# Gated low-rank FFN, causal attention with Winograd products, then FFN again

A Trainium2 kernel in raw Bass, and a series of changes to it. Each change is traced through the code, then its result is given.

The kernel normalises 1024 tokens, applies a routed low-rank feed-forward layer, runs attention over 16 pairs of heads, and applies the feed-forward layer once more. Query, key and value projections use seven block products each (M1 to M7), accumulated in PSUM banks such as `acc[g]` and `yz`. Most matrix products split each operand into a high and a low float32r part and issue three matmuls through `mm3`. PE runs the products, ACT rounds high parts, DVE forms low parts and adds the output tiles into `x`, and Pool prepares weights and forms some low parts too. Every engine has its own instruction stream, and counted semaphores such as `kx_ready`, `fill_ready` and `fill_done` order the streams.

## The inputs

The reference program's inputs, by name, type and shape:

~~~text
L0_attn_hidden_states: float32 [4, 256, 512]
L0_attn_wq: float32 [512, 6144]
L0_attn_wkv: float32 [512, 8256]
L0_attn_wo: float32 [4096, 512]
L0_ffn_A: float32 [64, 16, 512]
L0_ffn_B: float32 [64, 512, 16]
L0_ffn_Wr: float32 [64, 512]
~~~

## The kernel

This version passes the check below. Parts that the changes do not touch are left out, as marked.

~~~python
from contextlib import ExitStack
import concourse.bass as bass
from concourse import mybir
F32 = mybir.dt.float32
F32R = mybir.dt.float32r
ALU = mybir.AluOpType
ACT = mybir.ActivationFunctionType
P = 128
D = 512
KD = D // P
TOKENS = 1024
NT = TOKENS // P
SEQ = 256
HALF = TOKENS // 2
TH = NT // 2
HEADS = 32
DH = 128
PAIRS = HEADS // 2
EXPERTS = 64
RANK = 16
TOPK = 16
KR = EXPERTS * RANK
NR = KR // P
UPW = EXPERTS + KR
WARM = 10
DC = 4
CHUNKS = ((0, 384), (384, 768), (768, UPW))
HEAD = (0, 1, 1, 0)
# ... lines 29 to 31 left out
KIND = {"q": 0, "k": 1}
GROUPS = 4
VOPS = 7
V_WEIGHT = (A11, A12, S2, S3, A22, S1, S4)
V_TOKEN = (B11, B21, T2, T3, N4, T1, B22)
V_ACC = (0, 2, 5, 6)
V_FIRST = (0, 1, 3)
V_BLOCKS = ((0, 0), (1, 0), (1, 1), (0, 1))
SLOTS = 3
EPS = 1e-5
SCALE = float(128 + 64) ** -0.5
MASKED = -1e30
TAKEN = -3.0e38
BIG = 3.0e38
def build_macaron(nc, x_in, up_w, down_w, wqk, wv, wo, out):
    ctx = ExitStack()
    with ctx:
# ... lines 49 to 134 left out
        keep_v = nc.dram_tensor("keep_v", [PAIRS, 2, 2, P, 2 * 2 * DH], F32, kind="Internal").ap()
        keep_vraw = nc.dram_tensor("keep_vraw", [PAIRS, 2, 2, P, 2 * DH], F32, kind="Internal").ap()
# ... lines 137 to 144 left out
        keep_up = [nc.dram_tensor(f"keep_up{i}", [P, KD * UPW], F32, kind="Internal").ap() for i in range(2)]
        keep_down = [nc.dram_tensor(f"keep_down{i}", [P, NR * D], F32, kind="Internal").ap() for i in range(2)]
        bank = [ctx.enter_context(nc.psum_tensor(f"bank{i}", [P, 512], F32)) for i in range(8)]
# ... lines 148 to 151 left out
        names = """x0_loaded x1_loaded xr_loaded up0_loaded up1_loaded up2_loaded up3_loaded
# ... lines 153 to 164 left out
            wo_hi_s wo_split w_sum_s wq_hi_s wk_hi_s wpro_hi wq_split wk_split
            qx_ready kx_ready qy_ready ky_ready q_snap k_snap q_sum k_sum
            scores_ready smax_ready exp_done rinv_ready p_ready pT_ready pT_hi_done pT_split
            q_hi_done q_split q22_split k_hi_done k_split k22_split
            fill_ready fill_done av_ready av_hi_done av_split""".split()
        s = {n: ctx.enter_context(nc.semaphore(n)) for n in names}
        up_loaded = [s[f"up{k}_loaded"] for k in range(KD)]
        down_loaded = [s[f"down{c}_loaded"] for c in range(DC)]
        def down_chunk(tensor, c):
            return tensor[:, c * NR // DC:(c + 1) * NR // DC, :].rearrange("p k n -> p (k n)")
# ... lines 175 to 179 left out
        def mm3(dst, a_hi, a_lo, b_hi, b_lo, first, last, onto=False):
            nc.tensor.matmul(dst, a_hi, b_lo, start=first, stop=False, skip_group_check=onto)
            nc.tensor.matmul(dst, a_lo, b_hi, start=False, stop=False, skip_group_check=onto)
            return nc.tensor.matmul(dst, a_hi, b_hi, start=False, stop=last, skip_group_check=onto)
# ... lines 184 to 197 left out
        def pe_ffn_up(pe, n, used=None, again=False):
            u_hi, u_lo = (upT2_hi, upT2_lo) if again else (upT_hi, upT_lo)
            pe.wait_ge(s["xT_split"], n + 1)
            for c, (a, b) in enumerate(CHUNKS):
                if used is not None and c < 2:
                    pe.wait_ge(s["fill_done"], used - 1 + c)
                for k in range(KD):
# ... lines 205 to 207 left out
        def pe_ffn_gated_transpose(pe, n):
            for i in range(NR):
                c = next(c for c, (a, b) in enumerate(CHUNKS) if EXPERTS + (i + 1) * P <= b)
                if i == 0 or c != before:
                    pe.wait_ge(s["hg_ready"], 3 * n + c + 1)
                before = c
# ... lines 214 to 217 left out
        def pe_ffn_down(pe, n, dst=fb, first=False, last_tile=False, again=False):
            d_hi, d_lo = (downT2_hi, downT2_lo) if again else (downT_hi, downT_lo)
            if not first and not last_tile:
                pe.wait_ge(s["combined"], n)
            for i in range(NR):
                if first and i % 2 == 0:
                    pe.wait_ge(s["down_split"], i // 2 + 1)
                if i % 4 == 0:
# ... lines 226 to 236 left out
        def product(g, dst, w, c, onto):
            for k in range(2):
                mm = mm3(dst[:, :], w_hi[g][:, w, k * P:(k + 1) * P], w_lo[g][:, w, k * P:(k + 1) * P],
                         xc_hi[:, c, k, :], xc_lo[:, c, k, :], k == 0 and not onto, k == 1, onto)
            return mm
        def pe_m1(pe, g, p):
            pe.wait_ge(s[f"w{g}_split"], 2 * p + 1)
            if not isinstance(p, int) or p > 0:
                pe.wait_ge(s[f"{g}_split"], 3 * p)
            product(g, acc[g], A11, B11, False).then_inc(s[f"{g}x_ready"], 1)
        def pe_m2(pe, g, p):
            if g == "k":
                pe.wait_ge(s["q_split"], 3 * p + (2 if not isinstance(p, int) or p > 0 else 1))
            elif not isinstance(p, int) or p > 0:
                pe.wait_ge(s["k_split"], 3 * p - 1)
            product(g, yz, A12, B21, False).then_inc(s[f"{g}y_ready"], 1)
        def pe_m6(pe, g, p):
            pe.wait_ge(s[f"{g}_snap"], 3 * p + 1)
            product(g, acc[g], S2, T2, True).then_inc(s[f"{g}x_ready"], 1)
# ... lines 256 to 261 left out
        def pe_m4(pe, g, p):
            pe.wait_ge(s[f"{g}_snap"], 3 * p + 3)
            product(g, yz, A22, N4, True).then_inc(s[f"{g}y_ready"], 1)
        def pe_m5(pe, g, p):
            pe.wait_ge(s[f"{g}_snap"], 3 * p + 2)
            product(g, acc[g], S1, T1, True).then_inc(s[f"{g}x_ready"], 1)
        def pe_m3(pe, g, p):
            pe.wait_ge(s[f"w{g}_split"], 2 * p + 2)
            pe.wait_ge(s[f"{g}_sum"], 3 * p + 3)
            product(g, acc[g], S4, B22, True).then_inc(s[f"{g}x_ready"], 1)
        def v_bank(i, c):
            return vacc[c] if i in V_ACC else vyz[c]
        def v_ready(i):
            return "vx_ready" if i in V_ACC else "vy_ready"
        def v_count(g, i, c):
            if i in V_ACC:
                return 4 * TH * g + TH * V_ACC.index(i) + c + 1
            return 3 * TH * g + TH * (1, 3, 4).index(i) + c + 1
        def low_count(g, block, c):
            return 8 * g + 2 * block + c // 2 + 1
        def sum_count(g, block, c):
            return 12 * g + 4 * block + c + 1
        def pe_v(pe, g, i, c):
            n = VOPS * g + i
            if c == 0:
                pe.wait_ge(s["v_weight_split"], n + 1)
            if i == 0 and g > 0:
                if c % 2 == 0:
                    pe.wait_ge(s["v_low"], low_count(g - 1, 3, c))
                else:
                    pe.wait_ge(s["v_raw12"], 2 * (g - 1) + c // 2 + 1)
            elif i == 1 and g > 0:
                if c % 2 == 0:
                    pe.wait_ge(s["v_low"], low_count(g - 1, 2, c))
# ... lines 296 to 313 left out
            for k in range(2):
                mm = mm3(v_bank(i, c)[:, :], xc_hi[:, V_TOKEN[i], k, cols], xc_lo[:, V_TOKEN[i], k, cols],
                         w[:, 0, k, :], w[:, 1, k, :], k == 0 and not onto, k == 1, onto)
            mm.then_inc(s[v_ready(i)], 1)
        def pe_output(pe, p, t):
            if t >= 2 or not isinstance(p, int) or p > 0:
                pe.wait_ge(s["fill_done"], 8 * p + t - 1)
            for h in range(2):
                last = mm3(fp[t % 2][:, :], attT_hi[:, h, t * P:(t + 1) * P],
                           attT_lo[:, h, t * P:(t + 1) * P], wo_hi[:, h, :], wo_lo[:, h, :],
                           h == 0, h == 1)
            last.then_inc(s["fill_ready"], 1)
# ... lines 326 to 337 left out
        def pe_prob_transpose(pe, u):
            for b in range(2):
                pe.wait_ge(s["p_ready"], 4 * u + 2 * b + 2)
                for i in range(3):
                    last = nc.tensor.transpose(sp[b][:, i * P:(i + 1) * P],
                                               prob[:, b, i * P:(i + 1) * P], ident[:])
                last.then_inc(s["pT_ready"], 1)
        def pe_attend(pe, p, j):
            u = 4 * p + j
            head, half = HEAD[j], j // 2
            if not (isinstance(p, int) and p == 0 and j == 0):
                pe.wait_ge(s["av_split"], u)
            if j == 0:
                pe.wait_ge(s["v0_loaded"], 64 * p + 64)
            elif j == 2:
                pe.wait_ge(s["v1_loaded"], 64 * p + 64)
            cols = slice(head * DH, (head + 1) * DH)
            for b in range(2):
                pe.wait_ge(s["pT_split"], 2 * u + b + 1)
                mm3(pv[:, b * SEQ:(b + 1) * SEQ], v[:, half, b, 0, cols], v[:, half, b, 1, cols],
                    pT_hi[:, b, :], pT_lo[:, b, :], True, False)
                last = nc.tensor.matmul(pv[:, b * SEQ + P:(b + 1) * SEQ], v_raw[:, half, b, cols],
                                        pT_raw[:, b, :], start=False, stop=True)
            last.then_inc(s["av_ready"], 1)
        def out_tiles(p, j):
            return (p, (0, 1)) if j == 3 else (p - 1, (2 * j + 2, 2 * j + 3))
        def pe_pair(pe, p, first=False, final=False):
            for j in range(4):
                u = 4 * p + j
                po, (ta, tb_) = out_tiles(p, j)
                out = not first or j == 3
                if not final:
                    if j == 0:
                        pe_m1(pe, "q", p + 1)
                        pe_m2(pe, "q", p + 1)
                    elif j == 1:
                        pe_m4(pe, "q", p + 1)
                        pe_m1(pe, "k", p + 1)
                    elif j == 2:
                        pe_m5(pe, "q", p + 1)
                        pe_m7(pe, "k", p + 1)
                    else:
                        pe_m3(pe, "q", p + 1)
                        pe_m5(pe, "k", p + 1)
                if out:
                    if j == 3:
                        pe.wait_ge(s["wo_split"], p + 1)
                    if j in (1, 3):
                        pe.wait_ge(s["av_split"], 4 * po + (4 if j == 1 else 2))
                    pe_output(pe, po, ta)
                pe_prob_transpose(pe, u)
                if not final:
                    if j == 0:
                        pe_m6(pe, "q", p + 1)
                        pe_m7(pe, "q", p + 1)
                    elif j == 1:
                        pe_m2(pe, "k", p + 1)
                        pe_m6(pe, "k", p + 1)
                    elif j == 2:
                        pe_m4(pe, "k", p + 1)
                    else:
                        pe_m3(pe, "k", p + 1)
                if out:
                    pe_output(pe, po, tb_)
                if j < 3:
                    pe.wait_ge(s["pT_split"], 2 * u + 2)
                    pe_scores(pe, p, j + 1)
                elif not final:
                    pe.wait_ge(s["pT_split"], 2 * u + 2)
                    pe_scores(pe, p + 1, 0)
                pe_attend(pe, p, j)
        def act_copy(dst, src):
            return nc.scalar.copy(dst, src)
        def act_down_hi(act, c):
            act.wait_ge(down_loaded[c], 16)
            act_copy(down_chunk(downT_hi, c), down_chunk(downT_raw, c)).then_inc(s["down_hi"], 1)
        def act_ffn_transposed(act, n):
            act.wait_ge(s["xT_ready"], n + 1)
            act_copy(xT_hi[:, :, :].rearrange("p k t -> p (k t)"), tb[:, :]).then_inc(s["xT_hi_done"], 1)
        def act_gated_transposed(act, n):
            for i in range(2):
                act.wait_ge(s["hT_ready"], 2 * n + i + 1)
                act_copy(hT_hi[:, 4 * i:4 * i + 4, :].rearrange("p k t -> p (k t)"),
                         eb[i][:, :]).then_inc(s["hT_hi_done"], 1)
        def act_gate_exp(act, n):
            act.wait_ge(s["negm_ready"], n + 1)
            nc.scalar.activation(gexp[:, :], scs[:, :], ACT.Exp, bias=negm[:, :],
                                 scale=1.0).then_inc(s["gexp_ready"], 1)
        def act_att_transposed(act, t):
            act.wait_ge(s["xaT_ready"], t + 1)
            act_copy(xc_hi[:, B11:B21 + 1, :, bass.ds(t * P, P)].rearrange("p i k t -> p (i k) t"),
                     lb[:, :].rearrange("p (k t) -> p k t", k=KD)).then_inc(s["xaT_hi_done"], 1)
        def act_att_transposed_half1(act, t, src=lb):
            cols = slice((t - TH) * P, (t - TH + 1) * P)
            act.wait_ge(s["xaT_ready"], t + 1)
            act_copy(half1_raw[:, :, :, cols].rearrange("p i k t -> p (i k) t"),
                     src[:, :].rearrange("p (k t) -> p k t", k=KD))
            act_copy(xc_hi[:, B12:B22 + 1, :, cols].rearrange("p i k t -> p (i k) t"),
# ... lines 436 to 449 left out
        def first_blocks(t):
            return t.rearrange("p (b i t) -> p b i t", b=2, i=2)[:, :, 0, :]
        def to_split(t, g):
            return t.rearrange("p (b i t) -> p b i t", b=2, i=2)[:, :, 1, :] if g == "q" else t
        def unit_tile(t, g, i):
            return t[g][:, i, :].rearrange("p (b t) -> p b t", b=2) if g == "q" else t[g][:, i, :]
        def act_rounded(g, i, src):
            act_copy(raw[g][:, i, :].rearrange("p (b t) -> p b t", b=2), first_blocks(src))
            act_copy(unit_tile(hi, g, i), to_split(src, g)).then_inc(s[f"{g}_hi_done"], 1)
        def act_snap1(act, g, p):
            act.wait_ge(s[f"{g}x_ready"], 4 * p + 1)
            if g == "k":
                act.wait_ge(s["q_sum"], 3 * p + 1)
            elif not isinstance(p, int) or p > 0:
                act.wait_ge(s["k_sum"], 3 * p - 2)
            act_copy(s1[:, :], acc[g][:, :]).then_inc(s[f"{g}_snap"], 1)
        def act_snap2(act, g, p):
            act.wait_ge(s[f"{g}x_ready"], 4 * p + 2)
            if g == "k":
                act.wait_ge(s["q_sum"], 3 * p + 2)
            elif not isinstance(p, int) or p > 0:
                act.wait_ge(s["k_sum"], 3 * p - 1)
            act_copy(s2[:, :], acc[g][:, :]).then_inc(s[f"{g}_snap"], 1)
        def act_snap7(act, g, p):
            act.wait_ge(s[f"{g}y_ready"], 3 * p + 2)
            if not isinstance(p, int) or p > 0:
                act.wait_ge(s[f"{g}22_split"], p)
            act_copy(s7[g][:, :], yz[:, :]).then_inc(s[f"{g}_snap"], 1)
        def act_c11(act, g, p):
            act.wait_ge(s[f"{g}_sum"], 3 * p + 1)
            act_rounded(g, 0, yz[:, :])
        def act_c21(act, g, p):
            act.wait_ge(s[f"{g}_sum"], 3 * p + 2)
            act_rounded(g, 1, yz[:, :])
        def act_c22(act, g, p):
            act.wait_ge(s[f"{g}_sum"], 3 * p + 3)
            act_rounded(g, 2, s7[g][:, :])
        def act_c12(act, g, p):
            act.wait_ge(s[f"{g}x_ready"], 4 * p + 4)
            act_rounded(g, 3, acc[g][:, :])
        def out_high(block, c, part):
            return out_hl[block % 2][:, c // 2, :, part, :]
        def out_plain(block, c):
            return out_raw[block % 2][:, c // 2, :, :]
        def v_src(block, c):
            return (vacc[c] if block == 3 else vyz[c])[:, :].rearrange("p (h n) -> p h n", h=2)
        def wait_stored(eng, g, block, c):
            uses = 2 * g + block // 2
            if uses > 0:
                eng.wait_ge(s[f"stored{block % 2}_{c}"], 32 * uses)
# ... lines 500 to 511 left out
        def act_v_snap(act, g, i, c):
            name, dst = {0: ("v_snap1", vs17), 2: ("v_snap2", vs2), 3: ("v_snap7", vs17)}[i]
            act.wait_ge(s[v_ready(i)], v_count(g, i, c))
            if i == 0 and g > 0:
                act.wait_ge(s["v_sum"], sum_count(g - 1, 2, c))
            elif i == 2 and g > 0:
                act.wait_ge(s["v_sum"], sum_count(g - 1, 1, c))
            elif i == 3:
# ... lines 520 to 528 left out
        def act_v_plain(act, g, c):
            act.wait_ge(s["vx_ready"], v_count(g, 6, c))
            wait_stored(act, g, 3, c)
            act_copy(out_plain(3, c), v_src(3, c)).then_inc(s["v_raw12"], 1)
# ... lines 533 to 538 left out
            def weight(i):
                if VOPS * g + i < VOPS * GROUPS:
                    act_v_weight(act, VOPS * g + i)
# ... lines 542 to 567 left out
        def act_attended(act, p, j):
            u = 4 * p + j
            head, half = HEAD[j], j // 2
            act.wait_ge(s["av_ready"], u + 1)
            if not isinstance(p, int) or p > 0:
                act.wait_ge(s["fill_ready"], 8 * p + (-4, -4, 0, 0)[j])
            act_copy(attT_hi[:, head, half * HALF:(half + 1) * HALF], pv[:, :]).then_inc(s["av_hi_done"], 1)
        def act_pair(act, p, first=False, final=False):
            for j in range(4):
                u = 4 * p + j
                if not (first and j == 0):
                    act_exp(act, u, 0)
                    act_attended(act, p if j else p - 1, (j - 1) % 4)
                    act_exp(act, u, 1)
                if not final:
                    if j == 0:
                        act_snap1(act, "q", p + 1)
# ... lines 585 to 594 left out
                act_prob_transposed(act, u)
                if not final:
                    if j == 0:
                        act_snap2(act, "q", p + 1)
# ... lines 599 to 604 left out
                    else:
                        act_c12(act, "k", p + 1)
            if final:
                act_attended(act, p, 3)
        def lo(dst, src, hi):
            return nc.vector.tensor_tensor(dst, src, hi.bitcast(F32), ALU.subtract)
        def dve_stats(dve, n, which, src):
            stats, var = (s["stats_a"], s["var_a"]) if which == 0 else (s["stats_b"], s["var_b"])
            nc.vector.bn_stats(st[which][:, :], src).then_inc(stats, 1)
            wait_alone(dve, stats, n + 1)
            nc.vector.bn_aggr(mv[which][:, :], st[which][:, :]).then_inc(var, 1)
        def dve_normalise(dve, n, which, src):
            dst, root, done = ((xn, s["rstd_a"], s["xn_ready"]) if which == 0
                               else (xa, s["rstd_b"], s["xa_ready"]))
            dve.wait_ge(root, n + 1)
            nc.vector.tensor_scalar(dst[:, :], src, mv[which][:, 0:1], rstd[which][:, :],
                                    ALU.subtract, ALU.mult).then_inc(done, 1)
# ... lines 622 to 636 left out
            def f32(tile, i):
                return tile[:, i, :, cols].bitcast(F32)
# ... lines 639 to 688 left out
        def dve_gate_inverse(dve, n):
            if not isinstance(n, int) or n > 0:
                dve.wait_ge(s["combined"], n)
            nc.vector.reciprocal(ginv[:, :], gsum[:, :]).then_inc(s["ginv_ready"], 1)
# ... lines 693 to 698 left out
        def xt(t):
            return x[:, bass.ds(t, 1), :].rearrange("p o d -> p (o d)")
        def dve_softmax_max(dve, u):
            for b in range(2):
                wait_alone(dve, s["scores_ready"], 2 * u + b + 1)
                for i, (a, e) in enumerate(((0, P), (P, 3 * P))):
                    c = 2 * b + i
                    nc.vector.tensor_tensor_reduce(
                        out=sp[b][:, a:e], in0=sp[b][:, a:e], in1=mask[:, a:e], scale=-SCALE,
                        scalar=BIG, op0=ALU.add, op1=ALU.min,
                        accum_out=nmax[:, c:c + 1]).then_inc(s["smax_ready"], 1)
# ... lines 710 to 718 left out
        def dve_low(dve, g, p, i, src):
            dve.wait_ge(s[f"{g}_hi_done"], 4 * p + i + 1)
            lo(unit_tile(lo_t, g, i), to_split(src, g), unit_tile(hi, g, i)).then_inc(s[f"{g}_split"], 1)
# ... lines 722 to 725 left out
        def dve_c11(dve, g, p):
            dve_c11_sum(dve, g, p)
            dve_low(dve, g, p, 0, yz[:, :])
# ... lines 729 to 732 left out
        def dve_c21(dve, g, p):
            dve_c21_sum(dve, g, p)
            dve_low(dve, g, p, 1, yz[:, :])
# ... lines 736 to 739 left out
        def dve_c12(dve, g, p):
            dve_low(dve, g, p, 3, acc[g][:, :])
# ... lines 742 to 753 left out
        def dve_v_low(dve, g, block, c):
            dve.wait_ge(s["v_hi_done"], low_count(g, block, c))
            lo(out_high(block, c, 1), v_src(block, c), out_high(block, c, 0)).then_inc(s["v_low"], 1)
# ... lines 757 to 763 left out
        def dve_v_group(dve, g):
# ... lines 765 to 769 left out
            dve_v_low(dve, g, 3, 2)
        def dve_output(dve, p, t):
            dve.wait_ge(s["fill_ready"], 8 * p + t + 1)
            nc.vector.tensor_tensor(x[:, t, :], fp[t % 2][:, :], x[:, t, :], ALU.add).then_inc(s["fill_done"], 1)
        def dve_prob_transposed(dve, u):
            for b in range(2):
                dve.wait_ge(s["pT_hi_done"], 2 * u + b + 1)
                lo(pT_lo[:, b, :], sp[b][:, 0:2 * P], pT_hi[:, b, :]).then_inc(s["pT_split"], 1)
        def dve_attended(dve, p, j):
            u = 4 * p + j
            head, half = HEAD[j], j // 2
            cols = slice(half * HALF, (half + 1) * HALF)
            dve.wait_ge(s["av_hi_done"], u + 1)
            lo(attT_lo[:, head, cols], pv[:, :], attT_hi[:, head, cols]).then_inc(s["av_split"], 1)
        def dve_pair(dve, p, first=False, final=False):
            for j in range(4):
                u = 4 * p + j
                po, (ta, tb_) = out_tiles(p, j)
                out = not first or j == 3
                if not (first and j == 0):
                    dve_normalise_probs(dve, u, 0)
                    dve_attended(dve, p if j else p - 1, (j - 1) % 4)
                    if j == 1 and not final:
                        dve_c21_sum(dve, "q", p + 1)
                    dve_normalise_probs(dve, u, 1)
                elif j == 1 and not final:
                    dve_c21_sum(dve, "q", p + 1)
                if not final:
                    if j == 0:
                        dve_c11(dve, "q", p + 1)
                    elif j == 1:
                        dve_low(dve, "q", p + 1, 1, yz[:, :])
                    elif j == 2:
                        dve_c22(dve, "q", p + 1)
                    else:
                        dve_c22(dve, "k", p + 1)
                        dve_c12(dve, "q", p + 1)
                if out:
                    dve_output(dve, po, ta)
                dve_prob_transposed(dve, u)
                if not final:
                    if j == 1:
                        dve_c11(dve, "k", p + 1)
                    elif j == 2:
                        dve_c21(dve, "k", p + 1)
                    elif j == 3:
                        dve_c12(dve, "k", p + 1)
                if out:
                    dve_output(dve, po, tb_)
                if final and j == 3:
                    dve.wait_ge(s["fill_done"], 8 * p + 1)
                    dve_stats(dve, NT, 0, x[:, 0, :])
                    dve_normalise(dve, NT, 0, x[:, 0, :])
                else:
                    dve_softmax_max(dve, u + 1)
            if final:
                dve_attended(dve, p, 3)
        def pool_rstd(pool, n, which):
            var, vareps, done = ((s["var_a"], s["vareps_a"], s["rstd_a"]) if which == 0
                                 else (s["var_b"], s["vareps_b"], s["rstd_b"]))
            wait_alone(pool, var, n + 1)
            nc.gpsimd.tensor_scalar(ve[which][:, :], mv[which][:, 1:2], EPS, 1.0, ALU.add,
                                    ALU.mult).then_inc(vareps, 1)
            pool.wait_ge(vareps, n + 1)
            nc.gpsimd.tensor_tensor(rstd[which][:, :], ve[which][:, :], half_neg[:, :],
                                    ALU.pow).then_inc(done, 1)
        def pool_split(pool, hi, lo_, raw, hi_done, hi_count, done):
            nc.gpsimd.tensor_copy(hi, raw).then_inc(hi_done, 1)
            pool.wait_ge(hi_done, hi_count)
            nc.gpsimd.tensor_tensor(lo_, raw, hi.bitcast(F32), ALU.subtract).then_inc(done, 1)
        def pool_wo(pool, p):
            pool_split(pool, wo_hi[:, :, :].rearrange("p k n -> p (k n)"),
                       wo_lo[:, :, :].rearrange("p k n -> p (k n)"), stage_wo[:, :],
                       s["wo_hi_s"], p + 1, s["wo_split"])
        def pool_w_operands(pool, g, p):
            i = 2 * p + KIND[g]
            pool.wait_ge(s["w_loaded"], 16 * (i + 1))
            n = 4 * i
            def add(out, a, b, op, after):
                if after:
                    pool.wait_ge(s["w_sum_s"], n + after)
                nc.gpsimd.tensor_tensor(stage_w[:, out, :], stage_w[:, a, :], stage_w[:, b, :],
                                        op).then_inc(s["w_sum_s"], 1)
            add(S1, A21, A22, ALU.add, 0)
            add(S3, A11, A21, ALU.subtract, 0)
            add(S2, S1, A11, ALU.subtract, 1)
            add(S4, A12, S2, ALU.subtract, 3)
        def pool_w_split(pool, g, p, part):
            a, b = ((0, S4), (S4, S4 + 1))[part]
            if part == 0:
                wait_alone(pool, s["w_sum_s"], 4 * (2 * p + KIND[g]) + 3)
            else:
                wait_alone(pool, s["w_sum_s"], 4 * (2 * p + KIND[g]) + 4)
            if not isinstance(p, int) or p > 0:
                wait_alone(pool, s[f"{g}x_ready"], 4 * p - 1 + part)
            pool_split(pool, w_hi[g][:, a:b, :].rearrange("p i n -> p (i n)"),
                       w_lo[g][:, a:b, :].rearrange("p i n -> p (i n)"),
                       stage_w[:, a:b, :].rearrange("p i n -> p (i n)"),
                       s[f"w{g}_hi_s"], 2 * p + part, s[f"w{g}_split"])
        V_SUMS = ((S1, A21, A22, ALU.add, 0), (S2, S1, A11, ALU.subtract, 1),
                  (S3, A11, A21, ALU.subtract, 0), (S4, A12, S2, ALU.subtract, 2))
        def pool_v_sum(pool, g, n, slices=1):
            t = stage_v[min(g, 1)]
            dst, a, b, op, after = V_SUMS[n]
            pool.wait_ge(s["stage_v_loaded"], 16 * (g + 1))
            if after:
                pool.wait_ge(s["v_weight_sum"], 4 * g + after)
            step = 2 // slices
            for k in range(0, 2, step):
                last = nc.gpsimd.tensor_tensor(t[:, dst, k:k + step, :], t[:, a, k:k + step, :],
                                               t[:, b, k:k + step, :], op)
            last.then_inc(s["v_weight_sum"], 1)
        def pool_v_weight(pool, n):
            g, i = n // VOPS, n % VOPS
            pool.wait_ge(s["v_weight_hi"], n + 1)
            r = ring[n % SLOTS]
            nc.gpsimd.tensor_tensor(r[:, 1, :, :], stage_v[min(g, 1)][:, V_WEIGHT[i], :, :],
                                    r[:, 0, :, :].bitcast(F32), ALU.subtract).then_inc(s["v_weight_split"], 1)
        def pool_v_first(pool, n):
            r, t = ring[n], stage_v[0]
            if n == 0:
                pool.wait_ge(s["stage_v_loaded"], 16)
            else:
                pool.wait_ge(s["up_ready"], 3 * NT)
                pool.wait_ge(s["kept"], 64)
            nc.gpsimd.tensor_copy(r[:, 0, :, :], t[:, V_WEIGHT[n], :, :]).then_inc(s["v_weight_hi"], 1)
            pool.wait_ge(s["v_weight_hi"], n + 1)
            for k in range(2):
                last = nc.gpsimd.tensor_tensor(r[:, 1, k, :], t[:, V_WEIGHT[n], k, :],
                                               r[:, 0, k, :].bitcast(F32), ALU.subtract)
            last.then_inc(s["v_weight_split"], 1)
        def pool_w_first(pool, g, n):
            a = 2 * n
            if n == 0:
                wait_alone(pool, s["w_sum_s"], 4 * KIND[g] + 3)
            nc.gpsimd.tensor_copy(w_hi[g][:, a:a + 2, :].rearrange("p i n -> p (i n)"),
                                  stage_w[:, a:a + 2, :].rearrange("p i n -> p (i n)")).then_inc(s["wpro_hi"], 1)
            pool.wait_ge(s["wpro_hi"], 3 * KIND[g] + n + 1)
            last = nc.gpsimd.tensor_tensor(w_lo[g][:, a:a + 2, :].rearrange("p i n -> p (i n)"),
                                           stage_w[:, a:a + 2, :].rearrange("p i n -> p (i n)"),
                                           w_hi[g][:, a:a + 2, :].rearrange("p i n -> p (i n)").bitcast(F32),
                                           ALU.subtract)
            if n == 2:
                last.then_inc(s[f"w{g}_split"], 1)
        def pool_v_phase(pool):
            for g in range(GROUPS):
                first_w = {1: "q", 2: "k"}.get(g)
                for j in range(VOPS):
                    if VOPS * g + j == 1:
                        pool.wait_ge(s["comb_split"], TH)
                    if VOPS * g + j + 2 < VOPS * GROUPS:
                        pool_v_weight(pool, VOPS * g + j + 2)
                    if g + 1 < GROUPS:
                        if j == 5:
                            pool_v_sum(pool, g + 1, 0)
                            pool_v_sum(pool, g + 1, 1)
                        elif j == 6:
                            pool_v_sum(pool, g + 1, 2)
                    if g > 0 and j == 0:
                        pool_v_sum(pool, g, 3)
                    if first_w:
                        if j == 1:
                            pool_w_operands(pool, first_w, 0)
                        elif 2 <= j <= 4:
                            pool_w_first(pool, first_w, j - 2)
                        elif j == 6:
                            pool_w_split(pool, first_w, 0, 1)
        def pool_c22(pool, g, p):
            pool.wait_ge(s[f"{g}_hi_done"], 4 * p + 3)
            nc.gpsimd.tensor_tensor(unit_tile(lo_t, g, 2), to_split(s7[g][:, :], g),
                                    unit_tile(hi, g, 2).bitcast(F32), ALU.subtract).then_inc(s[f"{g}22_split"], 1)
        def pool_w(pool, g, p):
            pool_w_operands(pool, g, p)
            pool_w_split(pool, g, p, 0)
            pool_w_split(pool, g, p, 1)
        def pool_pair(pool, p, first=False, last_w=False, final=False):
            if not final:
                pool_w(pool, "k", p + 1)
            if not (final or last_w):
                pool_w_operands(pool, "q", p + 2)
                pool_w_split(pool, "q", p + 2, 0)
            if not first:
                wait_alone(pool, s["fill_ready"], 8 * p)
            wait_alone(pool, s["wo_loaded"], 16 * (p + 1))
            pool_wo(pool, p)
            if final:
                return
            pool_c22(pool, "q", p + 1)
            if not last_w:
                pool_w_split(pool, "q", p + 2, 1)
            pool_c22(pool, "k", p + 1)
        def load_wo(sp_, p):
            sp_.dma_start(stage_wo[:, :], wo[bass.ds(p, 1), :, :].rearrange("o p n -> (o p) n")).then_inc(s["wo_loaded"], 16)
# ... lines 963 to 968 left out
        def load_stage_v(sp_, g):
            sp_.dma_start(stage_v[min(g, 1)][:, 0:4, :, :].rearrange("p i k n -> p (i k n)"),
                          wv[g]).then_inc(s["stage_v_loaded"], 16)
# ... lines 972 to 987 left out
        def load_w(sp_, g, p):
            i = 2 * p + KIND[g]
            sp_.dma_start(stage_w[:, 0:4, :].rearrange("p i n -> p (i n)"),
                          wqk[bass.ds(i, 1), :, :].rearrange("o p n -> (o p) n")).then_inc(s["w_loaded"], 16)
        def load_pair(sp_, p, last_w=False, final=False):
            if not final:
                sp_.wait_ge(s["wq_split"], 2 * p + 4)
                load_w(sp_, "k", p + 1)
            if not isinstance(p, int) or p > 0:
                sp_.wait_ge(s["av_ready"], 4 * p)
                load_v(sp_, p, 1)
            if not (final or last_w):
                sp_.wait_ge(s["wk_split"], 2 * p + 4)
                load_w(sp_, "q", p + 2)
            if not final:
                sp_.wait_ge(s["av_ready"], 4 * p + 2)
                load_v(sp_, p + 1, 0)
# ... lines 1005 to 1008 left out
        def _(sync):
# ... lines 1010 to 1050 left out
            load_pair(sync, PAIRS - 2, last_w=True)
            load_pair(sync, PAIRS - 1, final=True)
            sync.wait_ge(s["kx_ready"], 4 * PAIRS)
            for i, t in enumerate((upT2_hi, upT2_lo)):
# ... lines 1055 to 1062 left out
        def _(pool):
# ... lines 1064 to 1070 left out
            nc.gpsimd.affine_select(out=ident[:, :], in_=ident[:, :], compare_op=ALU.not_equal, fill=1.0,
                                    base=0, pattern=[[-1, P]], channel_multiplier=1).then_inc(s["consts_ready"], 1)
            for c in (0, 2 * P):
                nc.gpsimd.affine_select(out=mask[:, c:c + P], in_=mask[:, c:c + P], compare_op=ALU.is_ge,
                                        fill=MASKED, base=0, pattern=[[-1, P]],
                                        channel_multiplier=1).then_inc(s["consts_ready"], 1)
            pool_rstd(pool, 1, 0)
            for c in range(DC):
                pool.wait_ge(s["down_hi"], c + 1)
                nc.gpsimd.tensor_tensor(down_chunk(downT_lo, c), down_chunk(downT_raw, c),
                                        down_chunk(downT_hi, c).bitcast(F32),
                                        ALU.subtract).then_inc(s["down_split"], 1)
            pool.wait_ge(s["up_split"], KD)
            pool_rstd(pool, 2, 0)
            pool_rstd(pool, 0, 1)
            pool_rstd(pool, 3, 0)
            pool_v_sum(pool, 0, 0, slices=2)
            pool_rstd(pool, 1, 1)
            pool_rstd(pool, 4, 0)
            pool_v_sum(pool, 0, 1, slices=2)
            pool_v_sum(pool, 0, 2, slices=2)
            pool_rstd(pool, 2, 1)
            pool_rstd(pool, 5, 0)
            pool_v_sum(pool, 0, 3, slices=2)
            pool_rstd(pool, 3, 1)
            pool_rstd(pool, 6, 0)
            pool_v_first(pool, 0)
            pool_rstd(pool, 4, 1)
            pool_rstd(pool, 7, 0)
            pool_rstd(pool, 5, 1)
            pool_v_first(pool, 1)
            pool_rstd(pool, 6, 1)
            pool_rstd(pool, 7, 1)
            pool_v_phase(pool)
            pool_w_operands(pool, "q", 1)
            pool.wait_ge(s["qy_ready"], 3)
            pool_w_split(pool, "q", 1, 0)
            pool_c22(pool, "q", 0)
            pool_w_split(pool, "q", 1, 1)
            pool_c22(pool, "k", 0)
            for c in range(TH):
                pool.wait_ge(s[f"stored0_{c}"], 32 * 2 * GROUPS)
            pool.wait_ge(s["ky_ready"], 3)
            pool_pair(pool, 0, first=True)
            with pool.Fori(1, PAIRS - 2) as p:
                pool_pair(pool, p)
            pool_pair(pool, PAIRS - 2, last_w=True)
            pool_pair(pool, PAIRS - 1, final=True)
            with pool.Fori(0, NT) as t:
                pool_rstd(pool, t + NT, 0)
        @block.tensor
        def _(pe):
            pe.wait_ge(s["warm_zeroed"], 1)
            for _ in range(WARM):
                nc.tensor.matmul(lb[:, 0:P], xa[:, 0:P], xa[:, 0:P], start=True, stop=True)
            pe.wait_ge(s["consts_ready"], 1)
            pe_ffn_transpose(pe, 0)
            pe_ffn_up_first(pe)
            pe_ffn_transpose(pe, 1)
            pe_ffn_gated_transpose(pe, 0)
            pe_ffn_up(pe, 1)
            pe_ffn_transpose(pe, 2)
            pe_ffn_down(pe, 0, first=True)
            pe_ffn_gated_transpose(pe, 1)
            pe_ffn_up(pe, 2)
            pe_ffn_transpose(pe, 3)
            pe_att_transpose(pe, 0, first=True)
            pe_ffn_down(pe, 1)
            with pe.Fori(3, NT - 1) as t:
                pe_ffn_gated_transpose(pe, t - 1)
                pe_ffn_up(pe, t)
                pe_ffn_transpose(pe, t + 1)
                pe_att_transpose(pe, t - 2)
                pe_ffn_down(pe, t - 1)
            pe_ffn_gated_transpose(pe, NT - 2)
            pe_ffn_up(pe, NT - 1)
            pe_att_transpose(pe, NT - 3)
            pe_ffn_down(pe, NT - 2)
# ... lines 1149 to 1163 left out
            for g in range(GROUPS):
                for i in range(2 if g == 0 else 0, VOPS):
                    for c in range(TH):
                        if g == 0 and i == 2:
                            pe.wait_ge(s["comb_split"], c + 1)
                        pe_v(pe, g, i, c)
# ... lines 1170 to 1188 left out
            with pe.Fori(1, PAIRS - 1) as p:
                pe_pair(pe, p)
            pe_pair(pe, PAIRS - 1, final=True)
            pe_ffn_transpose(pe, NT)
            pe.wait_ge(s["av_split"], 4 * PAIRS)
            for t in range(2, NT):
                pe_output(pe, PAIRS - 1, t)
            pe.wait_ge(s["upagain_loaded"], 32)
            pe_ffn_up(pe, NT, used=8 * PAIRS, again=True)
# ... lines 1198 to 1210 left out
        def _(act):
# ... lines 1212 to 1275 left out
            with act.Fori(1, PAIRS - 1) as p:
                act_pair(act, p)
            act_pair(act, PAIRS - 1, final=True)
            act_ffn_transposed(act, NT)
            act_gate_exp(act, NT)
# ... lines 1281 to 1289 left out
        def _(dve):
            dve.wait_ge(s["x0_loaded"], 16)
            dve_stats(dve, 0, 0, x[:, 0, :])
            dve_normalise(dve, 0, 0, x[:, 0, :])
            for k in range(KD):
                dve.wait_ge(s["up_hi"], k + 1)
# ... lines 1296 to 1302 left out
            def step(t, n, att=True, last=False, early=False, stats=True, half1=False, combined=None):
                if not last and stats:
                    dve_stats(dve, n + 1, 0, xt(t + 1))
                if not early:
# ... lines 1307 to 1310 left out
                if not last:
                    dve_normalise(dve, n + 1, 0, xt(t + 1))
                if att:
                    dve_normalise(dve, t - 2, 1, xt(t - 2))
                dve_route(dve, n)
                if not last:
# ... lines 1317 to 1323 left out
            def stats_after(t):
                wait_alone(dve, s["combined"], t + 1)
                dve_stats(dve, t, 1, xt(t))
# ... lines 1327 to 1340 left out
            dve_gate_inverse(dve, NT - 1)
            dve_normalise(dve, NT - 2, 1, x[:, NT - 2, :])
            dve_combined(dve, NT - 3)
            dve_att_transposed_half1(dve, NT - 2)
            dve_combine(dve, NT - 1, NT - 1)
            stats_after(NT - 1)
            dve_normalise(dve, NT - 1, 1, x[:, NT - 1, :])
            dve_combined(dve, NT - 2)
            dve_v_sum(dve, 0, 0, 0)
# ... lines 1350 to 1364 left out
            dve.wait_ge(s["consts_ready"], 3)
            dve_softmax_max(dve, 0)
            dve_low(dve, "q", 0, 1, yz[:, :])
            dve_normalise_probs(dve, 0, 0)
# ... lines 1369 to 1375 left out
            with dve.Fori(1, PAIRS - 1) as p:
                dve_pair(dve, p)
            dve_pair(dve, PAIRS - 1, final=True)
            dve_ffn_transposed(dve, NT)
            for t in range(2, NT):
                dve_output(dve, PAIRS - 1, t)
            dve.wait_ge(s["fill_done"], 8 * PAIRS)
            step(0, NT, att=False, early=True)
# ... lines 1384 to 1389 left out
def kernel(L0_attn_hidden_states, L0_attn_wq, L0_attn_wkv, L0_attn_wo, L0_ffn_A, L0_ffn_B, L0_ffn_Wr):
# ... lines 1391 to 1408 left out
    aps = [nc.dram_tensor(n, v.shape, F32, kind="ExternalInput").ap() for n, v in arrays.items()]
    out = nc.dram_tensor("out", [NT, P, D], F32, kind="ExternalOutput").ap()
# ... lines 1411 to 1414 left out
~~~

## The check

Each version is built for the chip and then run in the instruction-level simulator with its race detector on. The run must end, and the outputs must be finite and agree with the reference within bounds. A version can fail by a data race (a PSUM bank conflict among them), a semaphore race, a deadlock, NaN or inf, wrong values, a read of memory that it has not written, or a refusal by the build. The simulator fills memory that was never written with NaN and refuses most reads of bytes that still belong to an earlier tile.

## Change 1, to the kernel above

~~~diff
--- before.py
+++ after.py
@@ -1110,7 +1110,6 @@
             pool_c22(pool, "k", 0)
             for c in range(TH):
                 pool.wait_ge(s[f"stored0_{c}"], 32 * 2 * GROUPS)
-            pool.wait_ge(s["ky_ready"], 3)
             pool_pair(pool, 0, first=True)
             with pool.Fori(1, PAIRS - 2) as p:
                 pool_pair(pool, p)
~~~

The change removes Pool's wait for `ky_ready` at 3 just before `pool_pair(pool, 0, first=True)`. Two things are to be checked: whether the `kx_ready` wait in `pool_w_split(pool, "k", 1, 0)` implies that `pe_m4` has finished reading `A22` from `w_hi["k"]` and `w_lo["k"]`, and whether the first `pool_wo`, which skips the `fill_ready` wait, stays ordered after earlier uses of the bytes it writes.

`pool_w_split(pool, "k", 1, 0)` waits for `kx_ready` at 4 - 1 + 0 = 3, a count raised by `pe_m1`, `pe_m6` and `pe_m5`. `pe_m4` raises `ky_ready` instead. Earlier in Pool's queue, `pool_c22(pool, "k", 0)` waits for `k_hi_done` at 3. The waits `4 * p + i + 1` in `dve_low` and `4 * p + 3` in `pool_c22` number the rounded blocks C11, C21, C22, C12, so count 3 stands behind `act_c21`, which reads `yz`. `pe_m4` accumulates into `yz`, and the race-free kernel above orders that read after it. No Pool line after `pool_c22` can supply that order. M4 and its read of `A22` are therefore complete before the split is issued.

The skipped `fill_ready` wait would ask for 8 * 0 = 0. Before `pool_wo` there remain the `stored0_` waits at 32 * 2 * 4 = 256, which match the eight uses of buffer 0 that `wait_stored` counts, and `wo_loaded` at 16. The deleted line repeated a condition `pool_c22` already established, so these writes lose no ordering.

Verdict: it passes the check.

Result: the version passed the check.

## Change 2, to the kernel above

~~~diff
--- before.py
+++ after.py
@@ -814,16 +814,18 @@
                         dve_c21(dve, "k", p + 1)
                     elif j == 3:
                         dve_c12(dve, "k", p + 1)
-                if out:
+                if final and j < 3:
+                    dve_softmax_max(dve, u + 1)
+                if out and (j >= 2 or final):
                     dve_output(dve, po, tb_)
                 if final and j == 3:
                     dve.wait_ge(s["fill_done"], 8 * p + 1)
                     dve_stats(dve, NT, 0, x[:, 0, :])
-                    dve_normalise(dve, NT, 0, x[:, 0, :])
-                else:
+                elif not final:
                     dve_softmax_max(dve, u + 1)
             if final:
                 dve_attended(dve, p, 3)
+                dve_normalise(dve, NT, 0, x[:, 0, :])
         def pool_rstd(pool, n, which):
             var, vareps, done = ((s["var_a"], s["vareps_a"], s["rstd_a"]) if which == 0
                                  else (s["var_b"], s["vareps_b"], s["rstd_b"]))
@@ -879,7 +881,7 @@
                 last = nc.gpsimd.tensor_tensor(t[:, dst, k:k + step, :], t[:, a, k:k + step, :],
                                                t[:, b, k:k + step, :], op)
             last.then_inc(s["v_weight_sum"], 1)
-        def pool_v_weight(pool, n):
+        def pool_v_weight(pool, n, slices=1):
             g, i = n // VOPS, n % VOPS
             pool.wait_ge(s["v_weight_hi"], n + 1)
             r = ring[n % SLOTS]
~~~

The change puts the final pair's `dve_softmax_max` before its second `dve_output`, moves the last `dve_normalise` after `dve_attended`, limits the second `dve_output` to `j >= 2 or final`, and gives `pool_v_weight` a `slices` parameter. Two things are to be checked: whether every `pe_output` tile is still added to `x` and counted in `fill_done`, and whether the final pair's scores become ready without the later `dve_output`.

`out_tiles` gives j = 3 tiles 0 and 1 of pair p, and j = 0, 1, 2 tiles 2 to 7 of pair p - 1. PE still issues both tiles at each j. DVE now runs `dve_output(dve, po, tb_)` under `if out and (j >= 2 or final):`, so tiles 3 and 5 are skipped in non-final pairs. Pair 0 adds tiles 0 and 1, so `fill_done` is 2. In pair 1, DVE adds tile 2 (3) and tile 4 (4). PE's tiles 3, 4 and 5 need 2, 3 and 4, so they issue, and `fill_ready` is 6.

At j = 2, `pe_output(pe, 0, 6)` waits for `fill_done` at 6 - 1 = 5 while the count is 4. DVE stands at `dve_output(dve, 0, 6)`, waiting for `fill_ready` at 7 while the count is 6. Each needs the other's next increment. Tiles 3 and 5 would also be missing from `x`, but the run stops first.

In the final pair, PE's tile `tb_` needs tile `tb_ - 2`, added one j earlier, so the moved softmax closes no circle of its own. Pair 15 is never reached.

Verdict: it deadlocks.

Result: the version deadlocked.

~~~text
DeadlockException: Deadlock detected!
simulate(): machine quiescent with 22 timeline(s) still parked — deadlock:
  core 0 I-2855: parked on DeviceAcquire { device: Engine { engine: PE, component: WAIT_STAGE }, role: OTHER, parts: DeviceParts { mask: 65535, mode: 0 } }
  core 0 I-2855: parked on SemWait { wait: SyncWait { sync_type: semaphore, id: 210, ant_name: Some("fill_done"), wait_mode: sem_ge_reg, wait_value: None, wait_reg: Some("PE_tmp_2852") }, receive_overhead_ns: 29 }
  core 0 I-2856: parked on DeviceAcquire { device: Engine { engine: PE, component: WAIT_STAGE }, role: OTHER, parts: DeviceParts { mask: 65535, mode: 0 } }
  core 0 I-2857: parked on DeviceAcquire { device: Engine { engine: PE, component: WAIT_STAGE }, role: OTHER, parts: DeviceParts { mask: 65535, mode: 0 } }
[cut]
~~~

## Change 3, on top of change 1

~~~diff
--- before.py
+++ after.py
@@ -385,6 +385,8 @@
                     if j in (1, 3):
                         pe.wait_ge(s["av_split"], 4 * po + (4 if j == 1 else 2))
                     pe_output(pe, po, ta)
+                    if j < 2:
+                        pe_output(pe, po, tb_)
                 pe_prob_transpose(pe, u)
                 if not final:
                     if j == 0:
@@ -397,7 +399,7 @@
                         pe_m4(pe, "k", p + 1)
                     else:
                         pe_m3(pe, "k", p + 1)
-                if out:
+                if out and j >= 2:
                     pe_output(pe, po, tb_)
                 if j < 3:
                     pe.wait_ge(s["pT_split"], 2 * u + 2)
@@ -806,6 +808,8 @@
                         dve_c12(dve, "q", p + 1)
                 if out:
                     dve_output(dve, po, ta)
+                    if j < 2:
+                        dve_output(dve, po, tb_)
                 dve_prob_transposed(dve, u)
                 if not final:
                     if j == 1:
@@ -814,7 +818,7 @@
                         dve_c21(dve, "k", p + 1)
                     elif j == 3:
                         dve_c12(dve, "k", p + 1)
-                if out:
+                if out and j >= 2:
                     dve_output(dve, po, tb_)
                 if final and j == 3:
                     dve.wait_ge(s["fill_done"], 8 * p + 1)
~~~

The change issues the second `pe_output` and the second `dve_output` directly after the first for `j < 2`, ahead of the probability transposes. Two things are to be checked: whether the `fill_ready` and `fill_done` waits on `fp` form no cycle between the tensor and vector queues, and whether the `attT_hi` and `attT_lo` columns read by the earlier `tb_` product are complete under the `av_split` waits before it.

`pe_output` waits for `fill_done` at `8 * p + t - 1`, the add of tile t - 2 that last used `fp[t % 2]`. At j = 0 the tiles are 2 and 3 of `po`, needing tiles 0 and 1, which DVE adds during j = 3 of the previous pair. At j = 1, tiles 4 and 5 need tiles 2 and 3, added in DVE's j = 0. At j = 2, tiles 6 and 7 need 4 and 5, added in j = 1. Both queues keep the tile order 2 to 7 under matching conditions. DVE's moved add needs only PE's moved product, issued ahead of `pe_prob_transpose`. Each `fill_done` wait reaches back to an earlier j, so no cycle forms.

Tiles 0 to 3 lie in half 0 of `attT_hi` and `attT_lo`, whose two heads come from attended steps 0 and 1. PE waited for `av_split` at `4 * po + 2` during j = 3, before tile 0. Tiles 4 and 5 follow the j = 1 wait at `4 * po + 4`, all four steps. `act_attended` overwrites half 0 only at `fill_ready` 8p - 4, which tile 3 of pair p - 1 raises.

Verdict: it passes the check.

Result: the version passed the check.
